# A change to a kernel

A Trainium2 kernel in raw Bass. Each change is traced through the code before it is run; then its result is given, and at the end why.

## The inputs

The reference program's inputs, by name, type and shape:

~~~text
L0_attn_x: float32 [4, 256, 256]
L0_attn_q_kernel: float32 [16, 256, 128]
L0_attn_kv_kernel: float32 [2, 8, 256, 128]
L0_attn_out_kernel: float32 [16, 128, 256]
L0_attn_q_norm_scale: float32 [128]
L0_attn_k_norm_scale: float32 [128]
L0_ffn_w_gate: float32 [256, 1024]
L0_ffn_w_up: float32 [256, 1024]
L0_ffn_w_down: float32 [1024, 256]
L1_attn_W_K: float32 [16, 128, 256]
L1_attn_W_Q: float32 [16, 128, 256]
L1_attn_W_V: float32 [16, 128, 256]
L1_attn_W_O: float32 [256, 2048]
L1_ffn_W1: float32 [1024, 256]
L1_ffn_W2: float32 [256, 1024]
L1_ffn_W3: float32 [1024, 256]
~~~

## The kernel

This version passes the check below. Parts that the changes do not touch are left out, as marked.

~~~python
from contextlib import ExitStack
import concourse.bass as bass
from concourse import mybir
F32 = mybir.dt.float32
F32R = mybir.dt.float32r
BF16 = mybir.dt.bfloat16
ALU = mybir.AluOpType
ACT = mybir.ActivationFunctionType
AX_X = mybir.AxisListType.X
P = 128
D = 256
NC = D // P
TOK = 1024
TILES = TOK // P
DH = 128
PAIRS = 8
UNITS = 8 * PAIRS
HID = 1024
LN_EPS = 1e-5
RMS_EPS = 1e-6
ATTN_SCALE = 0.08838834764831845
ROPE_BASE = 10000.0
LOW = -3.0e38
MASKED = -1.0e30
WA = (1024, 1536)
WA_FFN = 2048
WB = 512
WB_FFN = 1024
FIRST_SLOT, LOOP_FROM, LOOP_STEP, LOOPS, LAST_SLOT = -5, 11, 16, 3, 70
FIRST_TAIL = UNITS - 8 + 7
HI_HI, HI_LO, LO_HI = (0, 0), (0, 1), (1, 0)
PASSES = (HI_HI, HI_LO, LO_HI)
def live(it, c):
    return it is not None or 0 <= c < UNITS
def need(eng, sem, it, c, per=1):
    if it is not None:
        eng.wait_ge(sem, it * (LOOP_STEP * per) + max(c, 1))
    elif c > 0:
        eng.wait_ge(sem, c)
# ... lines 40 to 44 left out
def build(nc, x_in, wa, wax, wb, wdown0, w2t, consts, scales, out):
    with ExitStack() as ctx:
        def sb(name, shape, dt=F32):
            return ctx.enter_context(nc.sbuf_tensor(name, shape, dt))
        def sem(name):
            return ctx.enter_context(nc.semaphore(name))
        bank = [ctx.enter_context(nc.psum_tensor(f"bank{i}", [P, 512], F32)) for i in range(8)]
        S_BANK, PJ_BANK, TQ_BANK, PT_BANK, O_BANK, OP_BANK = 0, 2, 4, 5, 6, 7
# ... lines 53 to 57 left out
        a_w = [[sb(f"a_{part}{s}", [P, WA_FFN], F32R) for part in ("hi", "lo")] for s in range(2)]
        b_w = [[sb(f"b_{part}{s}", [P, WB_FFN], F32R) for part in ("hi", "lo")] for s in range(2)]
# ... lines 60 to 62 left out
        scores = sb("scores", [P, 2, 384])
# ... lines 64 to 83 left out
        had_r = sb("had_r", [P, P], F32R)
# ... lines 85 to 90 left out
        gate = sb("gate", [P, 2, 512])
        hid = qk[:, :, :].rearrange("p (b h) t -> p b (h t)", b=2).rearrange("p b (j t) -> p b j t", j=4)
        mag = v[:, 0, :, :].rearrange("p t d -> p (t d)").rearrange("p (j t) -> p j t", j=4)
        cmp = sb("cmp", [P, 6, 512], BF16)
        cnt = sb("cnt", [P, 4, 512], BF16)
        encf = [e[:, :, :].rearrange("p h t -> p (h t)").rearrange("p (j t) -> p j t", j=4) for e in enc]
        w2_a = sb("w2_a", [P, 8, D])
        w2_b = v[:, 1, :, :]
        w2_s = [sb("w2_hi", [P, 512], F32R), sb("w2_lo", [P, 512], F32R)]
        s_x = [sem(f"x_loaded{i}") for i in range(4)]
        s_ident, s_rope, s_mask = sem("identity_loaded"), sem("rotation_loaded"), sem("masks_loaded")
        s_scl, s_w2 = sem("scales_loaded"), sem("w2_loaded")
        s_zero, s_half, s_tab, s_scq, s_hadr = (sem(n) for n in ("zero_set", "half_set", "tables_made", "qscale_made", "had_copied"))
        ln = {n: sem("ln_" + n) for n in ("stats", "mv", "ve", "r", "xn", "turned", "hi", "lo")}
# ... lines 105 to 107 left out
        at = [{n: sem(f"L{L}_{n}") for n in names} for L in range(2)]
# ... lines 109 to 111 left out
        ff = [{n: sem(f"F{f}_{n}") for n in fnames} for f in range(2)]
        s_bf, s_w2hi, s_w2lo, s_hadmm, s_hadev = (sem(n) for n in ("butterfly", "w2_hi_made", "w2_lo_made", "had_product", "w2_made"))
# ... lines 114 to 131 left out
        def ln_pool(pool, st, t):
            i = 8 * st + t
            pool.wait_ge(ln["ve"], i + 1)
            nc.gpsimd.tensor_tensor(ln_r[:, t:t + 1], ln_ve[:, t:t + 1], neg_half[:, 0:1], ALU.pow).then_inc(ln["r"], 1)
        def ln_dve_scale(dve, st, t):
            i = 8 * st + t
            dve.wait_ge(ln["r"], i + 1)
            if i >= 4:
                dve.wait_ge(ln["turned"], i - 3)
            nc.vector.tensor_scalar(xn[:, t % 4, :], x[:, t, :], ln_mv[:, t, 0:1], ln_r[:, t:t + 1],
                                    ALU.subtract, ALU.mult).then_inc(ln["xn"], 1)
        def ln_pe(pe, st, t, bk):
            i = 8 * st + t
            pe.wait_ge(ln["xn"], i + 1)
            for c in range(NC):
                mm = pe.transpose(bank[bk][:, c * P:(c + 1) * P], xn[:, t % 4, c * P:(c + 1) * P], ident)
            mm.then_inc(ln["turned"], 1)
        def ln_act(act, st, t, bk):
            i = 8 * st + t
            act.wait_ge(ln["turned"], i + 1)
            src = bank[bk][:, 0:D].rearrange("p (c t) -> p c t", c=NC)
            nc.scalar.copy(xT[0][:, :, t * P:(t + 1) * P], src).then_inc(ln["hi"], 1)
        def ln_dve_lo(dve, st, t, bk):
            i = 8 * st + t
            dve.wait_ge(ln["hi"], i + 1)
            src = bank[bk][:, 0:D].rearrange("p (c t) -> p c t", c=NC)
            nc.vector.tensor_tensor(xT[1][:, :, t * P:(t + 1) * P], src, xT[0][:, :, t * P:(t + 1) * P].bitcast(F32),
                                    ALU.subtract).then_inc(ln["lo"], 1)
        def pe_slot(pe, L, it, c):
# ... lines 161 to 211 left out
            if L == 1:
                m = c + 5
                if live(it, m):
                    t, slot = m % 8, (m // 8) % 2
                    if it is None and m < 8:
                        pe.wait_ge(ln["lo"], 16 + m + 1)
                    need(pe, s["vev"], it, m)
                    for i, (g, (l, r)) in enumerate([(g, p) for g in range(NC) for p in PASSES]):
                        mm = pe.matmul(bank[TQ_BANK][:, 0:D], xT[l][:, g, t * P:(t + 1) * P],
# ... lines 221 to 249 left out
        def act_slot(act, L, it, c):
# ... lines 251 to 264 left out
            if live(it, m):
# ... lines 266 to 272 left out
                else:
                    half, w = t // 4, t % 4
                    need(act, s["scores"], it, m - t + 4 * half - 4)
                    nc.scalar.copy(qk[:, w, half * 512:(half + 1) * 512], bank[PJ_BANK + m % 2][:, :]).then_inc(s["qkev"], 1)
            if L == 0:
                m = c + 2
                if live(it, m):
# ... lines 280 to 284 left out
            if live(it, c):
# ... lines 286 to 289 left out
                for r, (c0, c1) in enumerate(((0, 128), (128, 384))):
                    scale = rms_r[:, 2 * b + r, hh:hh + 1] if L == 0 else float(DH) ** -0.5
                    nc.scalar.activation(probs[:, c % 4, c0:c1], scores[:, c % 2, c0:c1], ACT.Exp,
                                         bias=negmax[:, c % 2, r:r + 1], scale=scale,
                                         accum_out=rowsum[:, c % 4, r:r + 1]).then_inc(s["exp"], 1)
        def dve_slot(dve, L, it, c):
            s = at[L]
            m = c - 1
            if live(it, m):
                need(dve, s["exp"], it, 2 * m + 2, 2)
                nc.vector.reciprocal(rinv[:, m % 4, :], rowsum[:, m % 4, :]).then_inc(s["rinv"], 1)
                need(dve, s["rinv"], it, m + 1)
                for r, (c0, c1) in enumerate(((0, 128), (128, 384))):
                    nc.vector.tensor_scalar(probs[:, m % 4, c0:c1], probs[:, m % 4, c0:c1], rinv[:, m % 4, r:r + 1], None,
                                            ALU.mult).then_inc(s["pnorm"], 1)
            m = c - 7
            if live(it, m):
                t = m % 8
                need(dve, s["op"], it, m + 1)
                nc.vector.tensor_tensor(x[:, t, :], bank[OP_BANK][:, 0:D], x[:, t, :], ALU.add).then_inc(s["opadd"], 1)
            if live(it, c):
                u = c % 8
                b, hh = u // 2, u % 2
                need(dve, s["scores"], it, c + 1)
                need(dve, s["exp"], it, 2 * c - 2, 2)
            m = c - 4
            if live(it, m):
                w = m % 8
                need(dve, s["ehi"], it, m + 1)
                dst = slice((w // 2) * D, (w // 2 + 1) * D)
                nc.vector.tensor_tensor(enc[1][:, w % 2, dst], bank[O_BANK][:, 0:D], enc[0][:, w % 2, dst].bitcast(F32),
                                        ALU.subtract).then_inc(s["elo"], 1)
            if live(it, c):
                for r, (c0, c1) in enumerate(((0, 128), (128, 384))):
                    nc.vector.tensor_tensor_reduce(out=scores[:, c % 2, c0:c1], in0=bank[S_BANK + c % 2][:, c0:c1],
                                                   in1=mask[L][:, c0:c1], scale=1.0, scalar=LOW, op0=ALU.add, op1=ALU.max,
                                                   accum_out=rowmax[:, c % 2, r:r + 1]).then_inc(s["max"], 1)
            if live(it, c):
                need(dve, s["max"], it, 2 * c + 2, 2)
                if L == 0:
                    need(dve, s["rp"], it, c - hh + 2)
# ... lines 331 to 333 left out
                else:
                    nc.vector.tensor_scalar(negmax[:, c % 2, :], rowmax[:, c % 2, :], -float(DH) ** -0.5, None,
                                            ALU.mult).then_inc(s["nb"], 1)
            m = c + 4
            if live(it, m):
                t = m % 8
                if L == 0:
# ... lines 341 to 361 left out
        def split(hi, lo, src, eng, s_hi, wait, s_lo):
            nc.gpsimd.tensor_tensor(hi, src, zero[:, 0:1].broadcast_to(list(src.shape)), ALU.add).then_inc(s_hi, 1)
            wait()
            nc.gpsimd.tensor_tensor(lo, src, hi.bitcast(F32), ALU.subtract).then_inc(s_lo, 1)
# ... lines 366 to 411 left out
        def slots(eng, L, body, head, tail):
            for c in range(FIRST_SLOT, LOOP_FROM):
                body(eng, L, None, c)
                if c < FIRST_SLOT + 4:
                    head(c - FIRST_SLOT + 4)
            with eng.Fori(0, LOOPS) as it:
                for j in range(LOOP_STEP):
                    body(eng, L, it, LOOP_FROM + j)
            for c in range(LOOP_FROM + LOOP_STEP * LOOPS, LAST_SLOT + 1):
                body(eng, L, None, c)
                tail(c - FIRST_TAIL)
        def pe_gate_up(pe, f, k):
            s, L = ff[f], at[f]
            th, t = k // 2, k % 2
            base = 16 * f + 8
            for j in range(4):
                i = 4 * k + j
                r = i % 3
                if j == 0:
# ... lines 431 to 437 left out
                    pe.wait_ge(s["h"], i - 2)
                elif i == 0:
                    pe.wait_ge(L["max"], 2 * UNITS)
                elif i == 1:
                    pe.wait_ge(L["rot" if f == 0 else "qkev"], UNITS)
                else:
                    pe.wait_ge(L["ptev"], UNITS)
                    pe.wait_ge(ln["lo"], base + 4)
                for up in range(2):
# ... lines 447 to 452 left out
                if k == 0:
                    for tile in ((4,), (5, 6), (7,), ())[j]:
# ... lines 455 to 458 left out
                        else:
                            pe.wait_ge(ln["lo"], base + tile - 1)
                        ln_pe(pe, 2 * f + 1, tile, 6 + tile % 2)
        def pe_down(pe, f, k):
            s, L = ff[f], at[f]
            t = k % 2
            for tt in range(4):
                d = 4 * k + tt
                if tt == 0:
                    pe.wait_ge(s["hi"], 4 * k + 4)
                    pe.wait_ge(s["lo"], 4 * k + 4)
                    if k < 2:
                        pe.wait_ge(s["w"], pieces_until(f, f"b{t}"))
                if d < 2:
                    pe.wait_ge(ln["lo"], 16 * f + 16)
                if f == 0 and tt == 0 and k == 2:
                    pe.wait_ge(s_hadev, 2)
                if d >= 2:
                    pe.wait_ge(s["xadd"], d - 1)
                for q, (j, (l, r)) in enumerate([(j, p) for j in range(4) for p in PASSES]):
                    mm = pe.matmul(bank[6 + d % 2][:, 0:D], encf[l][:, j, tt * P:(tt + 1) * P],
                                   b_w[t][r][:, j * D:(j + 1) * D], start=q == 0, stop=q == 11)
                mm.then_inc(s["down"], 1)
        def pe_hadamard(pe, q):
            pe.wait_ge(s_w2lo, q + 1)
            pe.wait_ge(ff[0]["xadd"], (4, 8, 12, 12)[q])
            if q:
                pe.wait_ge(s_hadev, q)
            for r in range(2):
                mm = pe.matmul(bank[6][:, :], had_r[:, :], w2_s[r][:, :], start=r == 0, stop=r == 1)
            mm.then_inc(s_hadmm, 1)
        def pe_ffn0(pe):
            pe_gate_up(pe, 0, 0)
            pe_gate_up(pe, 0, 1)
            pe_gate_up(pe, 0, 2)
            pe_down(pe, 0, 0)
            pe_gate_up(pe, 0, 3)
            pe.wait_ge(s_hadr, 1)
            pe_hadamard(pe, 0)
            pe.wait_ge(s_hadev, 1)
            pe_down(pe, 0, 1)
            pe_hadamard(pe, 1)
            pe_down(pe, 0, 2)
            for t in range(4):
                pe.wait_ge(ff[0]["xadd"], 12)
                pe.wait_ge(s_hadev, 2)
                pe.wait_ge(ln["lo"], 16 + max(t - 1, 0))
                ln_pe(pe, 2, t, 6 + t % 2)
            pe.wait_ge(ln["lo"], 20)
            pe_hadamard(pe, 2)
            pe_hadamard(pe, 3)
            pe.wait_ge(s_hadev, 4)
            pe_down(pe, 0, 3)
        def pe_ffn1(pe):
            pe_gate_up(pe, 1, 0)
            pe_gate_up(pe, 1, 1)
# ... lines 515 to 520 left out
        def act_silu(act, f, i):
            s = ff[f]
            act.wait_ge(s["gate"], i + 1)
            if i >= 2:
                act.wait_ge(s["h"], i - 1)
            nc.scalar.activation(gate[:, i % 2, :], bank[2 * (i % 3)][:, :], ACT.Silu).then_inc(s["silu"], 1)
        def act_ln_gate(act, f):
            st = 2 * f + 1
            ln_act(act, st, 4, 6)
            act_silu(act, f, 0)
            ln_act(act, st, 5, 7)
            ln_act(act, st, 6, 6)
            act_silu(act, f, 1)
            ln_act(act, st, 7, 7)
            act_silu(act, f, 2)
            act_silu(act, f, 3)
        def act_hi(act, f, k):
            s = ff[f]
            if k == 0:
                act.wait_ge(at[f]["op"], UNITS)
            else:
                act.wait_ge(s["down"], 4 * k)
            for j in range(4):
                act.wait_ge(s["hs" if f == 0 else "h"], 4 * k + j + 1)
                nc.scalar.copy(encf[0][:, j, :], hid[:, k % 2, j, :]).then_inc(s["hi"], 1)
        def act_hadamard(act, q):
            act.wait_ge(s_hadmm, q + 1)
            nc.scalar.mul(w2_a[:, 2 * q:2 * q + 2, :].rearrange("p a d -> p (a d)"), bank[6][:, :],
                          float(HID) ** -0.5).then_inc(s_hadev, 1)
        def act_ffn0(act):
            s = ff[0]
            act_ln_gate(act, 0)
            for k in range(4):
                if k:
                    for j in range(4):
                        act_silu(act, 0, 4 * k + j)
                if k == 0:
                    act.wait_ge(at[0]["pv"], UNITS)
                for j in range(4):
                    act.wait_ge(s["h"], 4 * k + j + 1)
                    if k:
                        act.wait_ge(s["cmp"], 6 * k)
                    nc.scalar.activation(mag[:, j, :], hid[:, k % 2, j, :], ACT.Abs).then_inc(s["abs"], 1)
                if k == 3:
                    act_hadamard(act, 0)
                if k:
                    act_hi(act, 0, k - 1)
            act_hadamard(act, 1)
            for t in range(4):
                ln_act(act, 2, t, 6 + t % 2)
            act_hadamard(act, 2)
            act_hadamard(act, 3)
            act_hi(act, 0, 3)
        def act_ffn1(act):
            act_ln_gate(act, 1)
# ... lines 576 to 583 left out
        def dve_hidden(dve, f, i):
            s = ff[f]
            k, j = i // 4, i % 4
            dve.wait_ge(s["silu"], i + 1)
            dve.wait_ge(s["up"], i + 1)
            if i == 0:
                dve.wait_ge(at[f]["scores"], UNITS)
            if k >= 2:
                dve.wait_ge(s["hi"], 4 * k - 4)
                dve.wait_ge(s["lo"], 4 * k - 4)
            nc.vector.tensor_tensor(hid[:, k % 2, j, :], bank[2 * (i % 3) + 1][:, :], gate[:, i % 2, :],
                                    ALU.mult).then_inc(s["h"], 1)
        def dve_ln_hidden(dve, f):
            st = 2 * f + 1
            ln_dve_scale(dve, st, 7)
            ln_dve_lo(dve, st, 4, 6)
            dve_hidden(dve, f, 0)
            ln_dve_lo(dve, st, 5, 7)
            ln_dve_lo(dve, st, 6, 6)
            dve_hidden(dve, f, 1)
            ln_dve_lo(dve, st, 7, 7)
            dve_hidden(dve, f, 2)
            dve_hidden(dve, f, 3)
        def dve_xadd(dve, f, k, tt):
            s = ff[f]
            d, t = 4 * k + tt, 4 * (k // 2) + tt
            dve.wait_ge(s["down"], d + 1)
            nc.vector.tensor_tensor(x[:, t, :], bank[6 + d % 2][:, 0:D], x[:, t, :], ALU.add).then_inc(s["xadd"], 1)
            if f == 0 and k % 2 == 1:
                dve.wait_ge(s["xadd"], d + 1)
                ln_dve_stats(dve, 2, t)
        def dve_compare(dve, k, n):
            s = ff[0]
            a, b = ((0, 1), (0, 2), (1, 2), (0, 3), (1, 3), (2, 3))[n]
            dve.wait_ge(s["abs"], 4 * k + b + 1)
            nc.vector.tensor_tensor(cmp[:, n, :], mag[:, a, :], mag[:, b, :], ALU.is_ge).then_inc(s["cmp"], 1)
        s_cnt = sem("kept_counts")
        def dve_keep(dve, k, between=()):
            s = ff[0]
            C01, C02, C12, C03, C13, C23 = range(6)
            rules = ((C01, C02, C03, ALU.add, ALU.is_ge, 1.5), (C12, C13, C01, ALU.subtract, ALU.is_ge, 0.5),
                     (C02, C12, C23, ALU.subtract, ALU.is_lt, 0.5), (C03, C13, C23, ALU.add, ALU.is_lt, 1.5))
            dve.wait_ge(s["cmp"], 6 * k + 6)
            for j, (a, b, _, _, _, _) in enumerate(rules):
                nc.vector.tensor_tensor(cnt[:, j, :], cmp[:, a, :], cmp[:, b, :], ALU.add).then_inc(s_cnt, 1)
            for j, (_, _, c, op, _, _) in enumerate(rules):
                dve.wait_ge(s_cnt, 8 * k + j + 1)
                nc.vector.tensor_tensor(cnt[:, j, :], cnt[:, j, :], cmp[:, c, :], op).then_inc(s_cnt, 1)
            for j, (_, _, _, _, keep, than) in enumerate(rules):
                dve.wait_ge(s_cnt, 8 * k + 4 + j + 1)
                h = hid[:, k % 2, j, :]
                nc.vector.scalar_tensor_tensor(out=h, in0=cnt[:, j, :], scalar=than, in1=h, op0=keep,
                                               op1=ALU.mult).then_inc(s["hs"], 1)
                if between and j % 2 == 1:
                    between[j // 2]()
        def dve_ffn0(dve):
            dve_ln_hidden(dve, 0)
            for k in range(4):
                if k:
                    for j in range(4):
                        dve_hidden(dve, 0, 4 * k + j)
                for n in range(6):
                    if k >= 2 and n in (0, 2, 3, 5):
                        dve_xadd(dve, 0, k - 2, (0, 2, 3, 5).index(n))
                    dve_compare(dve, k, n)
                if k < 3:
                    dve_keep(dve, k)
            for t in range(4):
                ln_dve_scale(dve, 2, t)
            def two(tt):
                dve_xadd(dve, 0, 2, tt)
                dve_xadd(dve, 0, 2, tt + 1)
            two(0)
            dve_keep(dve, 3, (lambda: two(2), lambda: None))
            for t in range(4):
                ln_dve_lo(dve, 2, t, 6 + t % 2)
            for tt in range(4):
                dve_xadd(dve, 0, 3, tt)
                if tt:
                    ln_dve_scale(dve, 2, 3 + tt)
            ln_dve_scale(dve, 2, 7)
        def dve_ffn1(dve):
            s = ff[1]
            dve_ln_hidden(dve, 1)
# ... lines 668 to 704 left out
        def pool_tail(pool, f):
            def tail(t):
                n = t + FIRST_TAIL - (LOOP_FROM + LOOP_STEP * LOOPS)
                if n < 5:
                    pool_piece(pool, f, n)
                if t >= 0:
                    ln_pool(pool, 2 * f + 1, t)
            return tail
        def pool_lo(pool, k):
            s = ff[0]
            for j in range(4):
                pool.wait_ge(s["hi"], 4 * k + j + 1)
                pool.wait_ge(s["down"], 4 * k) if k else pool.wait_ge(at[0]["op"], UNITS)
                nc.gpsimd.tensor_tensor(encf[1][:, j, :], hid[:, k % 2, j, :], encf[0][:, j, :].bitcast(F32),
                                        ALU.subtract).then_inc(s["lo"], 1)
# ... lines 720 to 768 left out
        def _(pool):
# ... lines 770 to 780 left out
                                            ALU.mult).then_inc(s_tab, 1)
            for t in range(4, TILES):
                ln_pool(pool, 0, t)
            slots(pool, 0, pool_slot, lambda t: None, pool_tail(pool, 0))
            for n in range(5, len(pieces[0])):
                pool_piece(pool, 0, n)
            pool.wait_ge(s_ident, 16)
            nc.gpsimd.tensor_tensor(had_r[:, :], cst[:, 128:256], zero[:, 0:1].broadcast_to([P, P]), ALU.add).then_inc(s_hadr, 1)
            pool_lo(pool, 0)
            pool.wait_ge(s_w2, 16)
            src, dst, n = w2_a[:, :, :], w2_b, 0
            for h in (4, 2, 1):
                a = src.rearrange("p (g s h) d -> p g s (h d)", s=2, h=h)
                b = dst.rearrange("p (g s h) d -> p g s (h d)", s=2, h=h)
                nc.gpsimd.tensor_tensor(b[:, :, 0, :], a[:, :, 0, :], a[:, :, 1, :], ALU.add).then_inc(s_bf, 1)
                nc.gpsimd.tensor_tensor(b[:, :, 1, :], a[:, :, 0, :], a[:, :, 1, :], ALU.subtract).then_inc(s_bf, 1)
                n += 2
                pool.wait_ge(s_bf, n)
                src, dst = dst, src
            def w2_part(q):
                if q:
                    pool.wait_ge(s_hadmm, q)
                split(w2_s[0][:, :], w2_s[1][:, :], src[:, 2 * q:2 * q + 2, :].rearrange("p a d -> p (a d)"), pool, s_w2hi,
                      lambda: pool.wait_ge(s_w2hi, q + 1), s_w2lo)
            w2_part(0)
            pool_lo(pool, 1)
            pool.wait_ge(raw_as[1][0], 16)
            pool.wait_ge(ff[0]["up"], 12)
            w = WA[1] // 4
            for part in range(4):
                cs = slice(part * w, (part + 1) * w)
                split(a_w[0][0][:, cs], a_w[0][1][:, cs], raw_a[:, 0, cs], pool, at[1]["a0hi"],
                      lambda: pool.wait_ge(at[1]["a0hi"], part + 1), at[1]["a0"])
            pool_lo(pool, 2)
            for t in range(4):
                ln_pool(pool, 2, t)
            w2_part(1)
            w2_part(2)
            w2_part(3)
            pool_lo(pool, 3)
            for t in range(4, 8):
                ln_pool(pool, 2, t)
            slots(pool, 1, pool_slot, lambda t: None, pool_tail(pool, 1))
            for n in range(5, len(pieces[1])):
                pool_piece(pool, 1, n)
        @block.scalar
        def _(act):
            act.dma_start(cst[:, 0:256], consts[:, 0:256]).then_inc(s_ident, 16)
            act.dma_start(raw_a[:, 0, 0:WA[0]], wa[0][0]).then_inc(raw_as[0][0], 16)
            act.dma_start(scl[:, :, :], scales).then_inc(s_scl, 16)
            act.dma_start(cst[:, 256:768], consts[:, 256:768]).then_inc(s_rope, 16)
            act.dma_start(cst[:, 768:1536], consts[:, 768:1536]).then_inc(s_mask, 16)
            act.wait_ge(raw_as[0][0], 16)
            nc.scalar.copy(a_w[0][0][:, 0:WA[0]], raw_a[:, 0, 0:WA[0]]).then_inc(at[0]["a0hi"], 1)
            for t in range(4):
                ln_act(act, 0, t, 4 + t)
            for L in range(2):
                def tail(t):
                    if 2 <= t < 6:
                        if t == 2:
                            act.wait_ge(at[L]["proj"], UNITS)
                            if L == 1:
                                act.wait_ge(at[L]["vproj"], UNITS)
                        ln_act(act, 2 * L + 1, t - 2, TQ_BANK)
                slots(act, L, act_slot, lambda t: ln_act(act, 2 * L, t, 6 + t % 2), tail)
                (act_ffn0, act_ffn1)[L](act)
        @block.vector
        def _(dve):
# ... lines 849 to 867 left out
            for L in range(2):
                def tail(t):
                    if 0 <= t:
                        dve.wait_ge(at[L]["opadd"], UNITS - 8 + t + 1)
                        ln_dve_stats(dve, 2 * L + 1, t)
                    if 1 <= t:
                        ln_dve_scale(dve, 2 * L + 1, t - 1)
                    if 2 <= t < 6:
                        ln_dve_lo(dve, 2 * L + 1, t - 2, TQ_BANK)
                slots(dve, L, dve_slot, lambda t: ln_dve_lo(dve, 2 * L, t, 6 + t % 2), tail)
                (dve_ffn0, dve_ffn1)[L](dve)
        @block.tensor
        def _(pe):
            pe.wait_ge(s_ident, 16)
            for t in range(4):
                ln_pe(pe, 0, t, 4 + t)
            for L in range(2):
                def head(t):
                    if L == 0:
                        pe.wait_ge(ln["lo"], t - 1)
                    else:
                        pe.wait_ge(ff[0]["xadd"], 16)
                        pe.wait_ge(ln["lo"], 16 + t - 1)
                    ln_pe(pe, 2 * L, t, 6 + t % 2)
                def tail(t):
                    if 1 <= t < 5:
                        if t == 1:
                            pe.wait_ge(at[L]["tqev" if L == 0 else "vev"], UNITS)
                        else:
                            pe.wait_ge(ln["lo"], 8 * (2 * L + 1) + t - 1)
                        ln_pe(pe, 2 * L + 1, t - 1, TQ_BANK)
                slots(pe, L, pe_slot, head, tail)
                (pe_ffn0, pe_ffn1)[L](pe)
def shape_constants(np):
    i = np.arange(P)
# ... lines 903 to 919 left out
def kernel(**inputs):
# ... lines 921 to 951 left out
    d = {n: nc.dram_tensor(f"in_{n}", v.shape, F32, kind="ExternalInput").ap() for n, v in arrays.items()}
    out = nc.dram_tensor("out", (TOK, D), F32, kind="ExternalOutput").ap()
# ... lines 954 to 958 left out
~~~

## The check

Each version is built for the chip and then run in the instruction-level simulator with its race detector on. The run must end, and the outputs must be finite and agree with the reference within bounds. A version can fail by a data race, a semaphore race, a deadlock, NaN or inf, wrong values, a read of memory that it has not written, or a refusal by the build. The simulator fills memory that was never written with NaN and refuses most reads of bytes that still belong to an earlier tile.

## Change 1, to the kernel above

~~~diff
--- before.py
+++ after.py
@@ -28,6 +28,7 @@
 WB_FFN = 1024
 FIRST_SLOT, LOOP_FROM, LOOP_STEP, LOOPS, LAST_SLOT = -5, 11, 16, 3, 70
 FIRST_TAIL = UNITS - 8 + 7
+HEAD_DOWN = -4
 HI_HI, HI_LO, LO_HI = (0, 0), (0, 1), (1, 0)
 PASSES = (HI_HI, HI_LO, LO_HI)
 def live(it, c):
@@ -91,11 +92,12 @@
         gate = sb("gate", [P, 2, 512])
         hid = qk[:, :, :].rearrange("p (b h) t -> p b (h t)", b=2).rearrange("p b (j t) -> p b j t", j=4)
         mag = v[:, 0, :, :].rearrange("p t d -> p (t d)").rearrange("p (j t) -> p j t", j=4)
-        cmp = sb("cmp", [P, 6, 512], BF16)
-        cnt = sb("cnt", [P, 4, 512], BF16)
+        work = sb("work", [P, 2560])
+        bits = work[:, :].bitcast(BF16).rearrange("p (n t) -> p n t", t=512)
+        cmp, cnt = bits[:, 0:6, :], bits[:, 6:10, :]
         encf = [e[:, :, :].rearrange("p h t -> p (h t)").rearrange("p (j t) -> p j t", j=4) for e in enc]
         w2_a = sb("w2_a", [P, 8, D])
-        w2_b = v[:, 1, :, :]
+        w2_b = work[:, 0:8 * D].rearrange("p (a d) -> p a d", d=D)
         w2_s = [sb("w2_hi", [P, 512], F32R), sb("w2_lo", [P, 512], F32R)]
         s_x = [sem(f"x_loaded{i}") for i in range(4)]
         s_ident, s_rope, s_mask = sem("identity_loaded"), sem("rotation_loaded"), sem("masks_loaded")
@@ -214,7 +216,7 @@
                 if live(it, m):
                     t, slot = m % 8, (m // 8) % 2
                     if it is None and m < 8:
-                        pe.wait_ge(ln["lo"], 16 + m + 1)
+                        pe.wait_ge(ln["lo"], 16 + 4 * (m // 4 + 1))
                     need(pe, s["vev"], it, m)
                     for i, (g, (l, r)) in enumerate([(g, p) for g in range(NC) for p in PASSES]):
                         mm = pe.matmul(bank[TQ_BANK][:, 0:D], xT[l][:, g, t * P:(t + 1) * P],
@@ -273,6 +275,8 @@
                 else:
                     half, w = t // 4, t % 4
                     need(act, s["scores"], it, m - t + 4 * half - 4)
+                    if it is None and m in (0, 2):
+                        act.wait_ge(ff[0]["lo"], 12 + 2 * m)
                     nc.scalar.copy(qk[:, w, half * 512:(half + 1) * 512], bank[PJ_BANK + m % 2][:, :]).then_inc(s["qkev"], 1)
             if L == 0:
                 m = c + 2
@@ -292,9 +296,8 @@
                     nc.scalar.activation(probs[:, c % 4, c0:c1], scores[:, c % 2, c0:c1], ACT.Exp,
                                          bias=negmax[:, c % 2, r:r + 1], scale=scale,
                                          accum_out=rowsum[:, c % 4, r:r + 1]).then_inc(s["exp"], 1)
-        def dve_slot(dve, L, it, c):
-            s = at[L]
-            m = c - 1
+        def dve_normalise(dve, L, it, c):
+            s, m = at[L], c - 1
             if live(it, m):
                 need(dve, s["exp"], it, 2 * m + 2, 2)
                 nc.vector.reciprocal(rinv[:, m % 4, :], rowsum[:, m % 4, :]).then_inc(s["rinv"], 1)
@@ -302,29 +305,32 @@
                 for r, (c0, c1) in enumerate(((0, 128), (128, 384))):
                     nc.vector.tensor_scalar(probs[:, m % 4, c0:c1], probs[:, m % 4, c0:c1], rinv[:, m % 4, r:r + 1], None,
                                             ALU.mult).then_inc(s["pnorm"], 1)
-            m = c - 7
+        def dve_residual(dve, L, it, c):
+            s, m = at[L], c - 7
             if live(it, m):
-                t = m % 8
                 need(dve, s["op"], it, m + 1)
-                nc.vector.tensor_tensor(x[:, t, :], bank[OP_BANK][:, 0:D], x[:, t, :], ALU.add).then_inc(s["opadd"], 1)
-            if live(it, c):
-                u = c % 8
-                b, hh = u // 2, u % 2
-                need(dve, s["scores"], it, c + 1)
-                need(dve, s["exp"], it, 2 * c - 2, 2)
-            m = c - 4
+                nc.vector.tensor_tensor(x[:, m % 8, :], bank[OP_BANK][:, 0:D], x[:, m % 8, :], ALU.add).then_inc(s["opadd"], 1)
+        def dve_enc_lo(dve, L, it, c):
+            s, m = at[L], c - 4
             if live(it, m):
                 w = m % 8
                 need(dve, s["ehi"], it, m + 1)
                 dst = slice((w // 2) * D, (w // 2 + 1) * D)
                 nc.vector.tensor_tensor(enc[1][:, w % 2, dst], bank[O_BANK][:, 0:D], enc[0][:, w % 2, dst].bitcast(F32),
                                         ALU.subtract).then_inc(s["elo"], 1)
+        def dve_scores_wait(dve, L, it, c):
+            s = at[L]
             if live(it, c):
+                need(dve, s["scores"], it, c + 1)
+                need(dve, s["exp"], it, 2 * c - 2, 2)
+        def dve_maxima(dve, L, it, c):
+            s = at[L]
+            if live(it, c):
+                b, hh = c % 8 // 2, c % 2
                 for r, (c0, c1) in enumerate(((0, 128), (128, 384))):
                     nc.vector.tensor_tensor_reduce(out=scores[:, c % 2, c0:c1], in0=bank[S_BANK + c % 2][:, c0:c1],
                                                    in1=mask[L][:, c0:c1], scale=1.0, scalar=LOW, op0=ALU.add, op1=ALU.max,
                                                    accum_out=rowmax[:, c % 2, r:r + 1]).then_inc(s["max"], 1)
-            if live(it, c):
                 need(dve, s["max"], it, 2 * c + 2, 2)
                 if L == 0:
                     need(dve, s["rp"], it, c - hh + 2)
@@ -334,6 +340,20 @@
                 else:
                     nc.vector.tensor_scalar(negmax[:, c % 2, :], rowmax[:, c % 2, :], -float(DH) ** -0.5, None,
                                             ALU.mult).then_inc(s["nb"], 1)
+        def dve_slot(dve, L, it, c):
+            s = at[L]
+            if c < UNITS - 4:
+                dve_normalise(dve, L, it, c)
+                dve_residual(dve, L, it, c)
+                dve_scores_wait(dve, L, it, c)
+                dve_enc_lo(dve, L, it, c)
+                dve_maxima(dve, L, it, c)
+            else:
+                dve_scores_wait(dve, L, it, c)
+                dve_maxima(dve, L, it, c)
+                dve_normalise(dve, L, it, c)
+                dve_residual(dve, L, it, c)
+                dve_enc_lo(dve, L, it, c)
             m = c + 4
             if live(it, m):
                 t = m % 8
@@ -412,19 +432,18 @@
         def slots(eng, L, body, head, tail):
             for c in range(FIRST_SLOT, LOOP_FROM):
                 body(eng, L, None, c)
-                if c < FIRST_SLOT + 4:
-                    head(c - FIRST_SLOT + 4)
+                head(c)
             with eng.Fori(0, LOOPS) as it:
                 for j in range(LOOP_STEP):
                     body(eng, L, it, LOOP_FROM + j)
             for c in range(LOOP_FROM + LOOP_STEP * LOOPS, LAST_SLOT + 1):
                 body(eng, L, None, c)
                 tail(c - FIRST_TAIL)
-        def pe_gate_up(pe, f, k):
+        def pe_gate_up(pe, f, k, tiles=range(4)):
             s, L = ff[f], at[f]
             th, t = k // 2, k % 2
             base = 16 * f + 8
-            for j in range(4):
+            for j in tiles:
                 i = 4 * k + j
                 r = i % 3
                 if j == 0:
@@ -438,6 +457,8 @@
                     pe.wait_ge(s["h"], i - 2)
                 elif i == 0:
                     pe.wait_ge(L["max"], 2 * UNITS)
+                    if f == 1:
+                        pe.wait_ge(s_hadev, 4)
                 elif i == 1:
                     pe.wait_ge(L["rot" if f == 0 else "qkev"], UNITS)
                 else:
@@ -459,10 +480,10 @@
                         else:
                             pe.wait_ge(ln["lo"], base + tile - 1)
                         ln_pe(pe, 2 * f + 1, tile, 6 + tile % 2)
-        def pe_down(pe, f, k):
+        def pe_down(pe, f, k, tiles=range(4)):
             s, L = ff[f], at[f]
             t = k % 2
-            for tt in range(4):
+            for tt in tiles:
                 d = 4 * k + tt
                 if tt == 0:
                     pe.wait_ge(s["hi"], 4 * k + 4)
@@ -471,8 +492,6 @@
                         pe.wait_ge(s["w"], pieces_until(f, f"b{t}"))
                 if d < 2:
                     pe.wait_ge(ln["lo"], 16 * f + 16)
-                if f == 0 and tt == 0 and k == 2:
-                    pe.wait_ge(s_hadev, 2)
                 if d >= 2:
                     pe.wait_ge(s["xadd"], d - 1)
                 for q, (j, (l, r)) in enumerate([(j, p) for j in range(4) for p in PASSES]):
@@ -480,35 +499,36 @@
                                    b_w[t][r][:, j * D:(j + 1) * D], start=q == 0, stop=q == 11)
                 mm.then_inc(s["down"], 1)
         def pe_hadamard(pe, q):
+            pe.wait_ge(at[1]["max"], 2 * UNITS)
             pe.wait_ge(s_w2lo, q + 1)
-            pe.wait_ge(ff[0]["xadd"], (4, 8, 12, 12)[q])
-            if q:
-                pe.wait_ge(s_hadev, q)
+            if q >= 2:
+                pe.wait_ge(s_hadev, q - 1)
             for r in range(2):
-                mm = pe.matmul(bank[6][:, :], had_r[:, :], w2_s[r][:, :], start=r == 0, stop=r == 1)
+                mm = pe.matmul(bank[S_BANK + q % 2][:, :], had_r[:, :], w2_s[r][:, :], start=r == 0, stop=r == 1)
             mm.then_inc(s_hadmm, 1)
+        def pe_ln1(pe, t):
+            if t < 2:
+                pe.wait_ge(ff[0]["h"], 14)
+            elif t != 4:
+                pe.wait_ge(ln["lo"], 16 + t - 1)
+            if t == 4:
+                pe.wait_ge(ff[0]["h"], 16)
+            ln_pe(pe, 2, t, 2 - 2 * (t // 4) + t % 2)
         def pe_ffn0(pe):
             pe_gate_up(pe, 0, 0)
             pe_gate_up(pe, 0, 1)
-            pe_gate_up(pe, 0, 2)
+            pe_gate_up(pe, 0, 2, (0, 1, 2))
             pe_down(pe, 0, 0)
-            pe_gate_up(pe, 0, 3)
-            pe.wait_ge(s_hadr, 1)
-            pe_hadamard(pe, 0)
-            pe.wait_ge(s_hadev, 1)
+            pe_gate_up(pe, 0, 2, (3,))
+            pe_gate_up(pe, 0, 3, (0, 1))
             pe_down(pe, 0, 1)
-            pe_hadamard(pe, 1)
-            pe_down(pe, 0, 2)
-            for t in range(4):
-                pe.wait_ge(ff[0]["xadd"], 12)
-                pe.wait_ge(s_hadev, 2)
-                pe.wait_ge(ln["lo"], 16 + max(t - 1, 0))
-                ln_pe(pe, 2, t, 6 + t % 2)
-            pe.wait_ge(ln["lo"], 20)
-            pe_hadamard(pe, 2)
-            pe_hadamard(pe, 3)
-            pe.wait_ge(s_hadev, 4)
-            pe_down(pe, 0, 3)
+            pe_gate_up(pe, 0, 3, (2, 3))
+            pe_ln1(pe, 0)
+            pe_ln1(pe, 1)
+            pe_down(pe, 0, 2, (0, 1))
+            pe_ln1(pe, 2)
+            pe_ln1(pe, 3)
+            pe_down(pe, 0, 2, (2, 3))
         def pe_ffn1(pe):
             pe_gate_up(pe, 1, 0)
             pe_gate_up(pe, 1, 1)
@@ -545,31 +565,33 @@
                 nc.scalar.copy(encf[0][:, j, :], hid[:, k % 2, j, :]).then_inc(s["hi"], 1)
         def act_hadamard(act, q):
             act.wait_ge(s_hadmm, q + 1)
-            nc.scalar.mul(w2_a[:, 2 * q:2 * q + 2, :].rearrange("p a d -> p (a d)"), bank[6][:, :],
+            nc.scalar.mul(w2_a[:, 2 * q:2 * q + 2, :].rearrange("p a d -> p (a d)"), bank[S_BANK + q % 2][:, :],
                           float(HID) ** -0.5).then_inc(s_hadev, 1)
+        def act_abs(act, i):
+            k, j = i // 4, i % 4
+            act.wait_ge(ff[0]["h"], i + 1)
+            if i == 0:
+                act.wait_ge(at[0]["pv"], UNITS)
+            elif k and j == 0:
+                act.wait_ge(ff[0]["cmp"], 6 * k)
+            nc.scalar.activation(mag[:, j, :], hid[:, k % 2, j, :], ACT.Abs).then_inc(ff[0]["abs"], 1)
         def act_ffn0(act):
-            s = ff[0]
             act_ln_gate(act, 0)
-            for k in range(4):
-                if k:
-                    for j in range(4):
-                        act_silu(act, 0, 4 * k + j)
-                if k == 0:
-                    act.wait_ge(at[0]["pv"], UNITS)
-                for j in range(4):
-                    act.wait_ge(s["h"], 4 * k + j + 1)
-                    if k:
-                        act.wait_ge(s["cmp"], 6 * k)
-                    nc.scalar.activation(mag[:, j, :], hid[:, k % 2, j, :], ACT.Abs).then_inc(s["abs"], 1)
-                if k == 3:
-                    act_hadamard(act, 0)
-                if k:
-                    act_hi(act, 0, k - 1)
-            act_hadamard(act, 1)
+            for i in range(4):
+                act_abs(act, i)
+            for k in range(3):
+                i = 4 * (k + 1)
+                act_silu(act, 0, i)
+                act_silu(act, 0, i + 1)
+                act_silu(act, 0, i + 2)
+                act_abs(act, i)
+                act_abs(act, i + 1)
+                act_silu(act, 0, i + 3)
+                act_abs(act, i + 2)
+                act_hi(act, 0, k)
+                act_abs(act, i + 3)
             for t in range(4):
-                ln_act(act, 2, t, 6 + t % 2)
-            act_hadamard(act, 2)
-            act_hadamard(act, 3)
+                ln_act(act, 2, t, 2 + t % 2)
             act_hi(act, 0, 3)
         def act_ffn1(act):
             act_ln_gate(act, 1)
@@ -589,8 +611,8 @@
             if i == 0:
                 dve.wait_ge(at[f]["scores"], UNITS)
             if k >= 2:
-                dve.wait_ge(s["hi"], 4 * k - 4)
-                dve.wait_ge(s["lo"], 4 * k - 4)
+                dve.wait_ge(s["hi"], 4 * k - 8 + j + 1)
+                dve.wait_ge(s["lo"], 4 * k - 8 + j + 1)
             nc.vector.tensor_tensor(hid[:, k % 2, j, :], bank[2 * (i % 3) + 1][:, :], gate[:, i % 2, :],
                                     ALU.mult).then_inc(s["h"], 1)
         def dve_ln_hidden(dve, f):
@@ -618,50 +640,63 @@
             dve.wait_ge(s["abs"], 4 * k + b + 1)
             nc.vector.tensor_tensor(cmp[:, n, :], mag[:, a, :], mag[:, b, :], ALU.is_ge).then_inc(s["cmp"], 1)
         s_cnt = sem("kept_counts")
-        def dve_keep(dve, k, between=()):
-            s = ff[0]
-            C01, C02, C12, C03, C13, C23 = range(6)
-            rules = ((C01, C02, C03, ALU.add, ALU.is_ge, 1.5), (C12, C13, C01, ALU.subtract, ALU.is_ge, 0.5),
-                     (C02, C12, C23, ALU.subtract, ALU.is_lt, 0.5), (C03, C13, C23, ALU.add, ALU.is_lt, 1.5))
-            dve.wait_ge(s["cmp"], 6 * k + 6)
-            for j, (a, b, _, _, _, _) in enumerate(rules):
-                nc.vector.tensor_tensor(cnt[:, j, :], cmp[:, a, :], cmp[:, b, :], ALU.add).then_inc(s_cnt, 1)
-            for j, (_, _, c, op, _, _) in enumerate(rules):
-                dve.wait_ge(s_cnt, 8 * k + j + 1)
-                nc.vector.tensor_tensor(cnt[:, j, :], cnt[:, j, :], cmp[:, c, :], op).then_inc(s_cnt, 1)
-            for j, (_, _, _, _, keep, than) in enumerate(rules):
+        C01, C02, C12, C03, C13, C23 = range(6)
+        KEEP = ((C01, C02, C03, ALU.add, ALU.is_ge, 1.5), (C12, C13, C01, ALU.subtract, ALU.is_ge, 0.5),
+                (C02, C12, C23, ALU.subtract, ALU.is_lt, 0.5), (C03, C13, C23, ALU.add, ALU.is_lt, 1.5))
+        def dve_count(dve, k, step):
+            for j, (a, b, c, op, _, _) in enumerate(KEEP):
+                if step == 0:
+                    if j == 0:
+                        dve.wait_ge(ff[0]["cmp"], 6 * k + 6)
+                    nc.vector.tensor_tensor(cnt[:, j, :], cmp[:, a, :], cmp[:, b, :], ALU.add).then_inc(s_cnt, 1)
+                else:
+                    dve.wait_ge(s_cnt, 8 * k + j + 1)
+                    nc.vector.tensor_tensor(cnt[:, j, :], cnt[:, j, :], cmp[:, c, :], op).then_inc(s_cnt, 1)
+        def dve_keep(dve, k):
+            for j, (_, _, _, _, keep, than) in enumerate(KEEP):
                 dve.wait_ge(s_cnt, 8 * k + 4 + j + 1)
                 h = hid[:, k % 2, j, :]
                 nc.vector.scalar_tensor_tensor(out=h, in0=cnt[:, j, :], scalar=than, in1=h, op0=keep,
-                                               op1=ALU.mult).then_inc(s["hs"], 1)
-                if between and j % 2 == 1:
-                    between[j // 2]()
+                                               op1=ALU.mult).then_inc(ff[0]["hs"], 1)
         def dve_ffn0(dve):
             dve_ln_hidden(dve, 0)
-            for k in range(4):
-                if k:
-                    for j in range(4):
-                        dve_hidden(dve, 0, 4 * k + j)
-                for n in range(6):
-                    if k >= 2 and n in (0, 2, 3, 5):
-                        dve_xadd(dve, 0, k - 2, (0, 2, 3, 5).index(n))
+            for k in range(3):
+                i = 4 * (k + 1)
+                for n in range(4):
                     dve_compare(dve, k, n)
-                if k < 3:
-                    dve_keep(dve, k)
-            for t in range(4):
-                ln_dve_scale(dve, 2, t)
-            def two(tt):
-                dve_xadd(dve, 0, 2, tt)
-                dve_xadd(dve, 0, 2, tt + 1)
-            two(0)
-            dve_keep(dve, 3, (lambda: two(2), lambda: None))
-            for t in range(4):
-                ln_dve_lo(dve, 2, t, 6 + t % 2)
-            for tt in range(4):
-                dve_xadd(dve, 0, 3, tt)
-                if tt:
-                    ln_dve_scale(dve, 2, 3 + tt)
-            ln_dve_scale(dve, 2, 7)
+                dve_hidden(dve, 0, i)
+                for n in range(4, 6):
+                    dve_compare(dve, k, n)
+                dve_count(dve, k, 0)
+                dve_hidden(dve, 0, i + 1)
+                dve_count(dve, k, 1)
+                if k == 2:
+                    for tt in range(4):
+                        dve_xadd(dve, 0, 1, tt)
+                dve_hidden(dve, 0, i + 2)
+                if k == 1:
+                    for tt in range(4):
+                        dve_xadd(dve, 0, 0, tt)
+                dve_keep(dve, k)
+                if k == 2:
+                    for t in range(4):
+                        ln_dve_scale(dve, 2, t)
+                dve_hidden(dve, 0, i + 3)
+            ln_dve_lo(dve, 2, 0, 2)
+            ln_dve_lo(dve, 2, 1, 3)
+            for n in range(4):
+                dve_compare(dve, 3, n)
+            dve_xadd(dve, 0, 2, 0)
+            ln_dve_lo(dve, 2, 2, 2)
+            ln_dve_lo(dve, 2, 3, 3)
+            dve_compare(dve, 3, 4)
+            dve_xadd(dve, 0, 2, 1)
+            dve_compare(dve, 3, 5)
+            dve_count(dve, 3, 0)
+            dve_xadd(dve, 0, 2, 2)
+            dve_count(dve, 3, 1)
+            dve_xadd(dve, 0, 2, 3)
+            dve_keep(dve, 3)
         def dve_ffn1(dve):
             s = ff[1]
             dve_ln_hidden(dve, 1)
@@ -709,7 +744,34 @@
                     pool_piece(pool, f, n)
                 if t >= 0:
                     ln_pool(pool, 2 * f + 1, t)
+                if f == 1 and 1 <= t <= 3:
+                    w2_part(pool, t)
             return tail
+        def w2_part(pool, q):
+            if q:
+                pool.wait_ge(s_hadmm, q)
+            split(w2_s[0][:, :], w2_s[1][:, :], w2_b[:, 2 * q:2 * q + 2, :].rearrange("p a d -> p (a d)"), pool, s_w2hi,
+                  lambda: pool.wait_ge(s_w2hi, q + 1), s_w2lo)
+        def pool_head(c):
+            if c == HEAD_DOWN:
+                for t in range(4, 8):
+                    ln_pool(nc.gpsimd, 2, t)
+            if c == 1:
+                nc.gpsimd.wait_ge(s_w2, 16)
+                nc.gpsimd.wait_ge(ff[0]["hs"], 16)
+            if 1 <= c <= 6:
+                n = c - 1
+                src, dst = ((w2_a, w2_b), (w2_b, w2_a))[n // 2 % 2]
+                h = 4 >> n // 2
+                a = src[:, :, :].rearrange("p (g s h) d -> p g s (h d)", s=2, h=h)
+                b = dst[:, :, :].rearrange("p (g s h) d -> p g s (h d)", s=2, h=h)
+                if n >= 2:
+                    nc.gpsimd.wait_ge(s_bf, 2 * (n // 2))
+                nc.gpsimd.tensor_tensor(b[:, :, n % 2, :], a[:, :, 0, :], a[:, :, 1, :],
+                                        (ALU.add, ALU.subtract)[n % 2]).then_inc(s_bf, 1)
+            if c == 7:
+                nc.gpsimd.wait_ge(s_bf, 6)
+                w2_part(nc.gpsimd, 0)
         def pool_lo(pool, k):
             s = ff[0]
             for j in range(4):
@@ -781,28 +843,12 @@
                                             ALU.mult).then_inc(s_tab, 1)
             for t in range(4, TILES):
                 ln_pool(pool, 0, t)
-            slots(pool, 0, pool_slot, lambda t: None, pool_tail(pool, 0))
+            slots(pool, 0, pool_slot, lambda c: None, pool_tail(pool, 0))
             for n in range(5, len(pieces[0])):
                 pool_piece(pool, 0, n)
             pool.wait_ge(s_ident, 16)
             nc.gpsimd.tensor_tensor(had_r[:, :], cst[:, 128:256], zero[:, 0:1].broadcast_to([P, P]), ALU.add).then_inc(s_hadr, 1)
             pool_lo(pool, 0)
-            pool.wait_ge(s_w2, 16)
-            src, dst, n = w2_a[:, :, :], w2_b, 0
-            for h in (4, 2, 1):
-                a = src.rearrange("p (g s h) d -> p g s (h d)", s=2, h=h)
-                b = dst.rearrange("p (g s h) d -> p g s (h d)", s=2, h=h)
-                nc.gpsimd.tensor_tensor(b[:, :, 0, :], a[:, :, 0, :], a[:, :, 1, :], ALU.add).then_inc(s_bf, 1)
-                nc.gpsimd.tensor_tensor(b[:, :, 1, :], a[:, :, 0, :], a[:, :, 1, :], ALU.subtract).then_inc(s_bf, 1)
-                n += 2
-                pool.wait_ge(s_bf, n)
-                src, dst = dst, src
-            def w2_part(q):
-                if q:
-                    pool.wait_ge(s_hadmm, q)
-                split(w2_s[0][:, :], w2_s[1][:, :], src[:, 2 * q:2 * q + 2, :].rearrange("p a d -> p (a d)"), pool, s_w2hi,
-                      lambda: pool.wait_ge(s_w2hi, q + 1), s_w2lo)
-            w2_part(0)
             pool_lo(pool, 1)
             pool.wait_ge(raw_as[1][0], 16)
             pool.wait_ge(ff[0]["up"], 12)
@@ -811,16 +857,12 @@
                 cs = slice(part * w, (part + 1) * w)
                 split(a_w[0][0][:, cs], a_w[0][1][:, cs], raw_a[:, 0, cs], pool, at[1]["a0hi"],
                       lambda: pool.wait_ge(at[1]["a0hi"], part + 1), at[1]["a0"])
-            pool_lo(pool, 2)
-            for t in range(4):
-                ln_pool(pool, 2, t)
-            w2_part(1)
-            w2_part(2)
-            w2_part(3)
+                if part == 1:
+                    for t in range(4):
+                        ln_pool(pool, 2, t)
+                    pool_lo(pool, 2)
             pool_lo(pool, 3)
-            for t in range(4, 8):
-                ln_pool(pool, 2, t)
-            slots(pool, 1, pool_slot, lambda t: None, pool_tail(pool, 1))
+            slots(pool, 1, pool_slot, pool_head, pool_tail(pool, 1))
             for n in range(5, len(pieces[1])):
                 pool_piece(pool, 1, n)
         @block.scalar
@@ -835,6 +877,12 @@
             for t in range(4):
                 ln_act(act, 0, t, 4 + t)
             for L in range(2):
+                def head(c):
+                    if L == 0 and c < -1:
+                        ln_act(act, 0, c + 9, 6 + (c + 1) % 2)
+                    elif L == 1 and HEAD_DOWN < c < HEAD_DOWN + 3:
+                        for t in (4, 5) if c == HEAD_DOWN + 1 else (6, 7):
+                            ln_act(act, 2, t, t % 2)
                 def tail(t):
                     if 2 <= t < 6:
                         if t == 2:
@@ -842,7 +890,9 @@
                             if L == 1:
                                 act.wait_ge(at[L]["vproj"], UNITS)
                         ln_act(act, 2 * L + 1, t - 2, TQ_BANK)
-                slots(act, L, act_slot, lambda t: ln_act(act, 2 * L, t, 6 + t % 2), tail)
+                    if L == 1 and 1 <= t < 5:
+                        act_hadamard(act, t - 1)
+                slots(act, L, act_slot, head, tail)
                 (act_ffn0, act_ffn1)[L](act)
         @block.vector
         def _(dve):
@@ -874,7 +924,19 @@
                         ln_dve_scale(dve, 2 * L + 1, t - 1)
                     if 2 <= t < 6:
                         ln_dve_lo(dve, 2 * L + 1, t - 2, TQ_BANK)
-                slots(dve, L, dve_slot, lambda t: ln_dve_lo(dve, 2 * L, t, 6 + t % 2), tail)
+                def head(c):
+                    if L == 0 and c < -1:
+                        ln_dve_lo(dve, 0, c + 9, 6 + (c + 1) % 2)
+                    elif L == 1 and c == HEAD_DOWN:
+                        for tt in range(4):
+                            dve_xadd(dve, 0, 3, tt)
+                            if tt:
+                                ln_dve_scale(dve, 2, 3 + tt)
+                        ln_dve_scale(dve, 2, 7)
+                    elif L == 1 and HEAD_DOWN < c < HEAD_DOWN + 3:
+                        for t in (4, 5) if c == HEAD_DOWN + 1 else (6, 7):
+                            ln_dve_lo(dve, 2, t, t % 2)
+                slots(dve, L, dve_slot, head, tail)
                 (dve_ffn0, dve_ffn1)[L](dve)
         @block.tensor
         def _(pe):
@@ -882,13 +944,15 @@
             for t in range(4):
                 ln_pe(pe, 0, t, 4 + t)
             for L in range(2):
-                def head(t):
-                    if L == 0:
-                        pe.wait_ge(ln["lo"], t - 1)
-                    else:
-                        pe.wait_ge(ff[0]["xadd"], 16)
-                        pe.wait_ge(ln["lo"], 16 + t - 1)
-                    ln_pe(pe, 2 * L, t, 6 + t % 2)
+                def head(c):
+                    if L == 0 and c < -1:
+                        pe.wait_ge(ln["lo"], c + 8)
+                        ln_pe(pe, 0, c + 9, 6 + (c + 1) % 2)
+                    elif L == 1 and c == HEAD_DOWN:
+                        pe_down(pe, 0, 3)
+                    elif L == 1 and HEAD_DOWN < c < HEAD_DOWN + 3:
+                        for t in (4, 5) if c == HEAD_DOWN + 1 else (6, 7):
+                            pe_ln1(pe, t)
                 def tail(t):
                     if 1 <= t < 5:
                         if t == 1:
@@ -896,6 +960,8 @@
                         else:
                             pe.wait_ge(ln["lo"], 8 * (2 * L + 1) + t - 1)
                         ln_pe(pe, 2 * L + 1, t - 1, TQ_BANK)
+                        if L == 1:
+                            pe_hadamard(pe, t - 1)
                 slots(pe, L, pe_slot, head, tail)
                 (pe_ffn0, pe_ffn1)[L](pe)
 def shape_constants(np):
~~~

### Trace

1. Hunks in order.
- `HEAD_DOWN = -4` is new.
- `work` [P,2560] F32 replaces `cmp` and `cnt`. `w2_b` moves from `v[:, 1]` into `work`.
- The V projection waits `ln["lo"]` in groups of four. The `qk` copy gains waits on `ff[0]["lo"]`.
- `dve_slot` is split into parts, reordered for c >= 60.
- `slots` passes c to `head`. `pe_gate_up` and `pe_down` take `tiles`. Gate/up of f=1 waits `s_hadev` 4.
- The Hadamard product moves to banks 0/1 and to the tail of layer 1. `pe_ln1` uses banks 2/3, then 0/1.
- `act_ffn0`, `dve_ffn0`, `dve_hidden`, the count helpers and the Pool butterfly order are rewritten.
- The third down group moves to the head at c=-4. The `s_hadr` wait and the head's `xadd` 16 wait are removed.

2. Space and views. `cmp` took 6·512·2 = 6144 bytes and `cnt` 4096, so 10240; `work` is 2560·4 = 10240. As BF16 it holds 5120 = 10·512 elements. `w2_b` takes 2048 of 2560 F32. The growth is zero.

3. Does the butterfly overwrite live `cmp`/`cnt`? At c=1 Pool waits `ff[0]["hs"]` 16, which the last `dve_keep(dve, 3)` increments after every comparison and count on the same DVE queue. Stages: n=0,1 `w2_a`→`w2_b`; n=2,3 back after `s_bf` 2; n=4,5 forward after 4. The result is in `w2_b`, which `w2_part` reads after `s_bf` 6. ACT overwrites `w2_a` only after `s_hadmm`, later than those reads. Closed.

4. `dve_ffn0` against `act_ffn0`, k=0. DVE: compares 0-3, h4, compares 4-5, count, h5, count, h6, keep 0, h7. ACT: silu 4, 5, 6, abs 4 (`cmp` 6, `h` 5), abs 5, silu 7 (`h` 6), abs 6, hi 0 (`hs` 4), abs 7 (`h` 8). Silu 6 waits `h` 5, that is h4, which needs only silu 4. No cycle. h8 overwrites `hid[0][0]` after `hi` 1 and `lo` 1; h12 waits 5 and 5. The finer counts match the tile read.

5. PE against DVE. PE: i=8, 9, 10, down 0, i=11, 12, 13, down 1, i=14, 15. In down 0, d=2 waits `xadd` 1; DVE adds it after h10, which needs `up` 11, issued earlier. In down 1, d=6 waits `xadd` 5; DVE reaches it after h13 (`up` 14, issued earlier). h14 follows those adds and needs i=14, behind down 1. h15 sits behind `ln_dve_scale(2, 0..3)`; Pool supplies `r` between split parts 1 and 2, after `pool_lo(1)`. The last trip closes: d=8 waits `xadd` 7, d=10 waits 9, d=11 waits 10, and DVE's order gives each after `down` 9 and 10.

6. `pe_ln1` banks. t=0,1 use banks 2,3, last used by i=13; `h` 14 covers gate and up. t=2 waits `lo` 17, t=3 `lo` 18. t=4 uses bank 0 (i=15) after `h` 16, and t=5 bank 1; t=6 waits `lo` 21, t=7 `lo` 22. V at c=-5 takes bank 4 after `lo` 20, which DVE increments after h15, so i=14 is read. Projections to banks 2/3 need tiles 0-3, so `lo` 20 as data. Scores in bank 0 after tile 6: V m=4 at c=-1 waits `lo` 24. The position of the scores in `pe_slot` is left out.

7. `qk` over `hid`. Row w maps to `hid[w//2]`, j = 2(w%2)+half. m=0,1 hit `hid[0]` (k=2), after `lo` 12; m=2,3 hit `hid[1]` (k=3), after `lo` 16. ACT's own hi reads precede. Closed.

8. Head of layer 1. c=-4: PE down 3 waits `hi` 16 and `lo` 16, from before the slots. DVE's xadd 12..15 and stats feed Pool's `ln_pool(2, 4..7)` in the same head; the scales wait `turned` 17..20, already made. At -3: tiles 4,5; at -2: 6,7, same order on PE, ACT and DVE. The removed `xadd` 16 wait: PE takes `xn` 24 for tile 7, issued by DVE after `xadd` 16, so banks 6/7 are free.

9. Do Pool slots -5 and -4 now run before down 3 has read `b_w[1]`? Formerly `ln_pool(2, 7)` held them back. `pool_lo(3)` has waited `down` 12, which frees `b_w[0]`, and `hi` 13, which follows all gate/up. What those two slots write is left out; nothing printed shows `b_w[1]`.

10. The removed `s_hadr` wait. `had_r` is written by Pool before `w2_part(0)`; PE waits `s_w2lo` 1 from a later Pool instruction. The Trainium skill makes the GpSimd queue strict FIFO per Q7 core, with completion only when all eight are done, so the later completion covers the earlier write.

11. Tail of layer 1. At t=1 (c=64) PE waits `max` 128, made by DVE in slot 63, then `s_w2lo` 1 from c=7. Pool t=1: `ln_pool`, then part 1 waits `s_hadmm` 1. ACT t=1 waits `s_hadmm` 1. Hadamard 1 at t=2 needs part 1; hadamard 2 needs `s_hadev` 1 and hadamard 3 needs 2, for banks 0 and 1. The gate of f=1 waits `s_hadev` 4 before bank 0. Each wait points to an equal or earlier tail.

12. Does a weight piece of f=1 read `w2_a` too early? Pieces n >= 5 follow tail 7, where `ve` 32 follows DVE's lo at t=5, itself after ACT's t=5 copy and so after `act_hadamard(3)`. Pieces 0-4 run at t <= 0, before the product; what they read is left out.

13. DVE order at c=60..63: scores wait and maxima now precede normalise(c-1). `scores[c%2]` is guarded by `exp` 2c-2, and `negmax[c%2]` likewise. A cycle would arise if PE slot c waited `pnorm` of c-1 before issuing scores c; that order is left out.

14. The printed lines close. The riskiest new access is the butterfly's write into `work`, closed by `nc.gpsimd.wait_ge(ff[0]["hs"], 16)`. Residual risk lies in unseen Pool pieces and PE slot order: a race or a hang. The forecast is a pass.

Verdict before the run: it passes the check (chance of passing: 69 in 100).

### Result

The version passed the check.

## Why change 1 passed

A near version deadlocked:

~~~text
DeadlockException: Deadlock detected!
simulate(): machine quiescent with 21 timeline(s) still parked — deadlock:
  core 0 I-1026: parked on SemWait { wait: SyncWait { sync_type: semaphore, id: 223, ant_name: Some("had_product"), wait_mode: sem_ge_imm, wait_value: Some(2), wait_reg: None }, receive_overhead_ns: 35 }
  core 0 I-195: parked on SemWait { wait: SyncWait { sync_type: semaphore, id: 219, ant_name: Some("F1_xadd"), wait_mode: sem_ge_imm, wait_value: Some(8), wait_reg: None }, receive_overhead_ns: 0 }
[cut]
~~~

From that version to this one:

~~~diff
--- before.py
+++ after.py
@@ -509,5 +509,5 @@
         def pe_ln1(pe, t):
             if t < 2:
-                pe.wait_ge(ff[0]["h"], 14 + t % 2 * 0)
+                pe.wait_ge(ff[0]["h"], 14)
             elif t != 4:
                 pe.wait_ge(ln["lo"], 16 + t - 1)
@@ -885,6 +885,4 @@
                             ln_act(act, 2, t, t % 2)
                 def tail(t):
-                    if L == 1 and 1 <= t < 5:
-                        act_hadamard(act, t - 1)
                     if 2 <= t < 6:
                         if t == 2:
@@ -893,4 +891,6 @@
                                 act.wait_ge(at[L]["vproj"], UNITS)
                         ln_act(act, 2 * L + 1, t - 2, TQ_BANK)
+                    if L == 1 and 1 <= t < 5:
+                        act_hadamard(act, t - 1)
                 slots(act, L, act_slot, head, tail)
                 (act_ffn0, act_ffn1)[L](act)
~~~

The new layer 1 tail could most easily have hung over ACT's issue order. For t from 2 to 4, PE's tail t first waits `pe.wait_ge(ln["lo"], 8 * (2 * L + 1) + t - 1)` and only afterwards issues `pe_hadamard(pe, t - 1)`.

In the near version ACT ran `act_hadamard(act, t - 1)` before `ln_act(act, 2 * L + 1, t - 2, TQ_BANK)`. At t=2:
- ACT waits `s_hadmm` 2.
- That product is behind PE's wait for `ln["lo"]` 25.
- DVE makes count 25 in `ln_dve_lo`, after `ln["hi"]` 25.
- ACT makes that in the `ln_act` queued behind its own wait.

The message fits ACT's side: I-1026 is parked on `had_product` at value 2. It does not name the engine, and Pool's `w2_part(pool, 2)` waits for the same value. The `F1_xadd` 8 wait is likely downstream.

In this version `ln_act` comes first. It needs only `ln["turned"]` 25, from PE's tail 1, and the waits for `proj` and `vproj`. DVE can then release PE, which issues product 1, and ACT evacuates it. At t=1 no `ln_act` runs, and PE has no `lo` wait there, so product 0 never closed a cycle.

The other edit, `14 + t % 2 * 0` to `14`, changes no value. The deciding rule comes from the code: a wait holds back what its engine issues later.

On a chip. No chip run of this version is shown, and a pass in the simulator leaves that open.

The trace in hindsight. The forecast was right, but the deciding order was not examined. Step 11 comes nearest: its "Each wait points to an equal or earlier tail" also fits the near version, whose cycle lies wholly inside tail 2. It omits PE's `ln["lo"]` 25 wait and the place of `ln_act` before `act_hadamard`. Step 14 names the butterfly as riskiest instead.

Step 5 is false in "DVE's order gives each after `down` 9 and 10": d=8's `xadd` 7 follows `down` 7; only `xadd` 9 and 10 follow those two. Step 4 is too narrow in "which needs only silu 4": h4 also waits `up` 5 and is queued behind compares 0-3, which wait for `abs`. Step 1 calls the group moved to the head the third; `pe_down(pe, 0, 3)` is the fourth.

Steps 6, 9, 12 and 13 leave doubts on left-out lines. The pass settles them for the simulator's run only.

To carry over. When work with a cross-engine wait is added to slots that several engines walk together, follow each wait through every engine's order inside one slot. Showing that each wait points to the same slot or an earlier one does not exclude a cycle.
